# A change to a kernel

A Trainium2 kernel in raw Bass. Each change is traced through the code before it is run; then its result is given, and at the end why.

## The inputs

From the reference program:

~~~python
kernel_name = 'mk_lm_tower_d4_tok_ids768_r4_a88902'
~~~

The reference program's inputs, by name, type and shape:

~~~text
x: int32 [16, 128]
L0_tok_token_emb_table: float32 [119547, 192]
L0_tok_token_type_emb_table: float32 [2, 192]
L0_tok_full_position_emb_table: float32 [128, 192]
L0_attn_Wq: float32 [192, 192]
L0_attn_bq: float32 [192]
L0_attn_Wk: float32 [192, 192]
L0_attn_bk: float32 [192]
L0_attn_Wv: float32 [192, 192]
L0_attn_bv: float32 [192]
L0_ffn_router_w: float32 [16, 192]
L0_ffn_w1: float32 [192, 3072]
L0_ffn_w2: float32 [3072, 192]
L1_attn_norm_w: float32 [192]
L1_attn_norm_b: float32 [192]
L1_attn_in_w: float32 [768, 192]
L1_attn_conv_w: float32 [384, 4]
L1_attn_conv_b: float32 [384]
L1_attn_xproj_w: float32 [44, 384]
L1_attn_dt_w: float32 [384, 12]
L1_attn_dt_b: float32 [384]
L1_attn_A_log: float32 [384, 16]
L1_attn_D: float32 [384]
L1_attn_out_w: float32 [192, 384]
L1_ffn_Wr: float32 [8, 192]
L1_ffn_W1: float32 [8, 768, 192]
L1_ffn_b1: float32 [8, 768]
L1_ffn_W2: float32 [8, 192, 768]
L1_ffn_b2: float32 [8, 192]
L1_ffn_sW1: float32 [768, 192]
L1_ffn_sb1: float32 [768]
L1_ffn_sW2: float32 [192, 768]
L1_ffn_sb2: float32 [192]
L2_attn_w_qkv: float32 [576, 192]
L2_attn_b_qkv: float32 [576]
L2_attn_w_proj: float32 [192, 192]
L2_attn_b_proj: float32 [192]
L2_ffn_P: float32 [8, 192, 16]
L2_ffn_C: float32 [8, 64, 16]
L2_ffn_W1: float32 [8, 64, 16, 32]
L2_ffn_b1: float32 [8, 64, 32]
L2_ffn_W2: float32 [8, 64, 32, 16]
L2_ffn_b2: float32 [8, 64, 16]
L2_ffn_G1: float32 [128, 64]
L2_ffn_g1b: float32 [64]
L2_ffn_G2: float32 [64, 192]
L2_ffn_g2b: float32 [192]
L3_attn_w_qkv: float32 [192, 2304]
L3_attn_scale: float32 [12]
L3_attn_w_out: float32 [768, 192]
L3_attn_b_out: float32 [192]
L3_ffn_switch_w: float32 [192, 8]
L3_ffn_switch_b: float32 [8]
L3_ffn_w1: float32 [8, 192, 768]
L3_ffn_b1: float32 [8, 768]
L3_ffn_w2: float32 [8, 768, 192]
L3_ffn_b2: float32 [8, 192]
~~~

## The kernel

This version passes the check below. Parts that the changes do not touch are left out, as marked.

~~~python
from contextlib import ExitStack
import concourse.bass as bass
from concourse import mybir
F32 = mybir.dt.float32
BF16 = mybir.dt.bfloat16
I32 = mybir.dt.int32
U32 = mybir.dt.uint32
U8 = mybir.dt.uint8
I16 = mybir.dt.int16
BF16_ONE = 0x3F80
ALU = mybir.AluOpType
ACT = mybir.ActivationFunctionType
AX = mybir.AxisListType
P = 128
NB = 16
D = 192
DC = 96
NG = 4
GS = NB // NG
GT = GS * P
T = NB * P
# ... lines 22 to 28 left out
    def round(self, i, per_round, before=0):
# ... lines 30 to 32 left out
    def end_round(self, before=0):
# ... lines 34 to 37 left out
    def step(self, ins):
        self.n += 1
        ins.then_inc(self.sem, 1)
        self.eng.wait_ge(self.sem, self.base + self.n)
class Stage:
# ... lines 43 to 52 left out
    def sb(self, name, shape, dt=F32):
        return self.ctx.enter_context(self.nc.sbuf_tensor(f"{self.name}_{name}", shape, dt))
    def psum(self, name, shape, dt=F32):
        return self.ctx.enter_context(self.nc.psum_tensor(f"{self.name}_{name}", shape, dt))
# ... lines 57 to 61 left out
def along(ap, axis, shape):
    return ap.unsqueeze(axis).to_broadcast(shape)
def embed_stage(nc, m, a):
    with Stage(nc, "emb") as s:
# ... lines 66 to 71 left out
        earlier = s.sb("earlier", [P, P])
# ... lines 73 to 79 left out
        counts = s.psum("counts", [P, 512])
        q_ps = [s.psum(f"q_ps{i}", [P, NW], BF16) for i in range(2)]
        row_ps = s.psum("row_ps", [P, 2, 512])
# ... lines 83 to 90 left out
        def _(sp):
# ... lines 92 to 96 left out
            sp.dma_start(m.ident[:], a["ident"]).then_inc(consts_in, 16)
# ... lines 98 to 127 left out
        def _(act):
            act.wait_ge(consts_in, 80)
            act.wait_ge(q_scaled, 1)
            for k in range(WC):
                nc.scalar.activation(q_diag[:, k, :], m.ident[0:DC, 0:DC], ACT.Copy, scale=q_scale[:, k:k + 1])\
                    .then_inc(q_diags, 1)
            act.wait_ge(q_turns, 1)
            for c in range(2):
                last = nc.scalar.activation(q_turned[:, c, :], q_ps[c][0:DC, :], ACT.Copy)
            last.then_inc(q_kept, 1)
            act.wait_ge(q_rows, 1)
            nc.scalar.activation(q_row[:].rearrange("p (n t) -> p n t", n=2), row_ps[:, :, 0:4 * DC], ACT.Copy)\
                .then_inc(q_kept, 1)
            act.wait_ge(seg_split, 1)
            for b in range(NB):
                last = nc.scalar.activation(second[:, b, :], types[:, 1, :], ACT.Copy, scale=seg_is[:, 1, b:b + 1])
            last.then_inc(second_ready, 1)
        @block.vector
        def _(v):
# ... lines 147 to 151 left out
            c.step(nc.vector.tensor_reduce(q_max[:], q_w[:], AX.X, ALU.max, apply_absolute_value=True))
# ... lines 153 to 155 left out
            c.step(nc.vector.tensor_tensor(q_w[:], q_w[:], along(q_inv[:], 2, full), ALU.mult))
            v.wait_ge(consts_in, 80)
            c.step(nc.vector.tensor_copy(m.bf_ident[:], m.ident[:]))
# ... lines 159 to 189 left out
        c.step(nc.vector.scalar_tensor_tensor(p, p, 1.0 / inverse, x, ALU.add, ALU.mult))
    c.step(nc.vector.tensor_scalar(bits, n, float(1 << 23), float(127 << 23), ALU.mult, ALU.add))
    c.step(nc.vector.scalar_tensor_tensor(x, p, 1.0, bits.bitcast(F32), ALU.add, ALU.mult))
def norm_stage(nc, m, a, name, src=None, router=None, n_routes=0, affine=None, add_src=False, ahead=(), gate=None,
               wide=None, tail=None):
    src = m.h if src is None else src
    HB, RING = NB // 2, 3
    with Stage(nc, name) as s:
        stats = s.sb("stats", [P, NB, 6])
        mean, apart, shifted = (s.sb(n, [P, NB]) for n in ("mean", "apart", "shifted"))
        var = s.sb("var", [P, NB])
# ... lines 201 to 214 stand in the diff
            gate.tiles(s, HB)
        block = s.block()
        def half(k):
            return slice(k * HB, (k + 1) * HB)
        @block.sync
        def _(sp):
            if router is not None:
                sp.dma_start(wr[:], a[router]).then_inc(w_in, 16)
            if affine is not None:
                sp.dma_start(gain[:], a[affine[0]]).then_inc(w_in, 16)
                sp.dma_start(shift[:], a[affine[1]]).then_inc(w_in, 16)
            if gate is not None and gate.bias:
# ... lines 227 to 230 left out
        def _(v):
            c = Chain(v, dve)
            def spread(k):
# ... lines 234 to 240 left out
                c.step(nc.vector.tensor_tensor(apart[:, at], even, odd, ALU.subtract))
# ... lines 242 to 246 left out
                v.sem_inc(var_ready, 1)
                c.step(nc.vector.tensor_scalar(mean[:, at], mean[:, at], 0.5, None, ALU.mult))
            def scales(k):
                at = half(k)
                v.wait_ge(std_ready, k + 1)
                c.step(nc.vector.reciprocal(rstd[:, at], std[:, at]))
                if affine is None:
                    newton_steps(nc, c, rstd[:, at], var[:, at], std[:, at])
                c.step(nc.vector.scalar_tensor_tensor(shifted[:, at], mean[:, at], -1.0, rstd[:, at], ALU.mult, ALU.mult))
                v.sem_inc(scaled, 1)
            def rows(g):
# ... lines 258 to 261 left out
                if affine is not None:
                    x = m.xn[:, at]
                    c.step(last)
                    v.wait_ge(act_rows, g + 1)
                    c.step(nc.vector.tensor_tensor(x, x, along(gain[:], 1, [P, GS, D]), ALU.mult))
                    last = nc.vector.tensor_tensor(x, x, along(shift[:], 1, [P, GS, D]), ALU.add)
                last.then_inc(rows_ready, 1)
            for k in range(2):
                spread(k)
            for k in range(2):
                scales(k)
                if affine is not None and k == 0:
# ... lines 274 to 276 left out
            if gate is not None:
# ... lines 278 to 280 left out
                for k in range(2):
                    v.wait_ge(logits_kept, (k + 1) * NG // 2)
                    gate.steps(nc, c, m, half(k))
            if tail is not None:
                tail(v)
        @block.tensor
        def _(pe):
            def turn(g):
                pe.wait_ge(rows_ready, g + 1)
                pe.wait_ge(act_rows, g + 1)
                if g >= RING:
                    pe.wait_ge(cols_ready, g - RING + 1)
                for t in range(g * GS, (g + 1) * GS):
                    at, x = slice(t % GS * P, (t % GS + 1) * P), m.xn[:, t, :]
                    bank = turned[g % RING]
                    if wide is None:
                        for c in range(2):
                            last = nc.tensor.transpose(bank[0:DC, c, at], x[:, c * DC:(c + 1) * DC], m.ident[:])
                    else:
# ... lines 300 to 331 stand in the diff
                nc.scalar.activation(std[:, half(k)], var[:, half(k)], ACT.Sqrt).then_inc(std_ready, 1)
            def keep_cols(g):
                act.wait_ge(turned_ready, g + 1)
                if wide is None:
                    nc.scalar.activation(m.xt[:, :, g * GT:(g + 1) * GT], turned[g % RING][0:DC], ACT.Copy)\
                        .then_inc(cols_ready, 1)
                else:
                    cols = slice(g * GT, (g + 1) * GT)
                    nc.scalar.activation(wide[:, 0, cols], turned[g % RING][:, 0], ACT.Copy)
                    for row in (0, D - P):
                        last = nc.scalar.activation(wide[row:row + D - P, 1, cols], turned[g % RING][0:D - P, 1],
                                                    ACT.Copy)
                    last.then_inc(cols_ready, 1)
            def rows(g):
                act.wait_ge(scaled, g * GS // HB + 1)
                for t in range(g * GS + GS // 2, (g + 1) * GS):
                    last = nc.scalar.activation(m.xn[:, t, :], src[:, t, :], ACT.Identity, bias=shifted[:, t:t + 1],
                                                scale=rstd[:, t:t + 1])
                last.then_inc(act_rows, 1)
            for k in range(2):
                root(k)
            rows(0)
            for g in range(NG):
                if g + 1 < NG:
# ... lines 356 to 363 stand in the diff
    with Stage(nc, name) as s:
        stats = s.sb("stats", [P, NB, 6])
        mean, apart, shifted, var, std, rstd, plain, second, std2, rstd2 = (
            s.sb(n, [P, NB]) for n in "mean apart shifted var std rstd plain second std2 rstd2".split())
        y = s.sb("y", [P, NB, D])
        gain = s.sb("gain", [P, D])
        shift = s.sb("shift", [P, D])
        turned = [s.psum(f"turned{i}", [P, 2, 512]) for i in range(RING)]
        names = "w_in dve var_ready std_ready scaled second_ready std2_ready y_rows act_rows rows_ready turned_ready cols_ready"
        (w_in, dve, var_ready, std_ready, scaled, second_ready, std2_ready, y_rows, act_rows, rows_ready, turned_ready,
         cols_ready) = (s.sem(n) for n in names.split())
# ... lines 375 to 386 left out
        def _(pool):
            for g in range(NG):
                pool.wait_ge(y_rows, g + 1)
                pool.wait_ge(act_rows, g + 1)
                nc.gpsimd.tensor_tensor(m.h[:, group(g)], m.h[:, group(g)], y[:, group(g)], ALU.add)
        @block.vector
        def _(v):
            c = Chain(v, dve)
            def spread(k):
# ... lines 396 to 400 left out
                c.step(nc.vector.tensor_tensor(apart[:, at], even, odd, ALU.subtract))
# ... lines 402 to 407 left out
                v.sem_inc(var_ready, 1)
                c.step(nc.vector.tensor_scalar(mean[:, at], mean[:, at], 0.5, None, ALU.mult))
            def first_scales(k):
                at = half(k)
                v.wait_ge(std_ready, k + 1)
# ... lines 413 to 415 left out
                v.sem_inc(scaled, 1)
# ... lines 417 to 425 left out
            def second_rows(g):
                v.wait_ge(y_rows, g + 1)
                v.wait_ge(act_rows, g + 1)
# ... lines 429 to 433 left out
                nc.vector.tensor_tensor(x, x, along(shift[:], 1, [P, GS, D]), ALU.add).then_inc(rows_ready, 1)
# ... lines 435 to 449 left out
        def _(pe):
            for g in range(NG):
                pe.wait_ge(rows_ready, g + 1)
                if g >= RING:
                    pe.wait_ge(cols_ready, g - RING + 1)
                for t in range(g * GS, (g + 1) * GS):
                    at, x = slice(t % GS * P, (t % GS + 1) * P), m.xn[:, t, :]
                    for c in range(2):
                        last = nc.tensor.transpose(turned[g % RING][0:DC, c, at], x[:, c * DC:(c + 1) * DC], m.ident[:])
                last.then_inc(turned_ready, 1)
        @block.scalar
        def _(act):
            def rows(g):
                act.wait_ge(scaled, g * GS // HB + 1)
# ... lines 464 to 466 left out
                last.then_inc(act_rows, 1)
            for k in range(2):
                act.wait_ge(var_ready, k + 1)
                nc.scalar.activation(std[:, half(k)], var[:, half(k)], ACT.Sqrt).then_inc(std_ready, 1)
# ... lines 471 to 476 left out
            for g in range(NG):
                act.wait_ge(turned_ready, g + 1)
                nc.scalar.activation(m.xt[:, :, g * GT:(g + 1) * GT], turned[g % RING][0:DC], ACT.Copy)\
                    .then_inc(cols_ready, 1)
class Gate:
# ... lines 482 to 484 left out
    def tiles(self, s, n):
# ... lines 486 to 488 left out
        self.e, self.rank, self.whole, self.part = (s.sb(x, [P, n, E]) for x in ("e", "rank", "whole", "part"))
# ... lines 490 to 492 left out
    def rank_steps(self, nc, c, vals):
# ... lines 494 to 502 left out
        c.step(nc.vector.tensor_reduce(self.rank[:], self.work[:], AX.X, ALU.add))
    def steps(self, nc, c, m, at):
        E, full = self.E, [P, self.n, self.E]
        lg, share, top_v, e, rank = m.logits[:, at, 0:E], m.gate[:, at, 0:E], self.top_v, self.e, self.rank
        if self.bias:
            c.step(nc.vector.tensor_tensor(lg, lg, along(self.bias_sb[:], 1, full), ALU.add))
        c.step(nc.vector.tensor_reduce(top_v[:], lg, AX.X, ALU.max))
        c.step(nc.vector.tensor_tensor(e[:], lg, along(top_v[:], 2, full), ALU.subtract))
        if not self.soft_first:
            self.rank_steps(nc, c, lg)
        exp_steps(nc, c, *(t[:].rearrange("p t e -> p (t e)") for t in (e, self.whole, self.part, self.bits)))
        if self.soft_first:
            c.step(nc.vector.tensor_reduce(top_v[:], e[:], AX.X, ALU.add))
            c.step(nc.vector.reciprocal(top_v[:], top_v[:]))
            c.step(nc.vector.tensor_tensor(e[:], e[:], along(top_v[:], 2, full), ALU.mult))
# ... lines 518 to 522 left out
        if self.keep_probs:
            c.step(nc.vector.tensor_reduce(m.prob_max[:, at], e[:], AX.X, ALU.max))
            c.step(nc.vector.tensor_copy(m.chosen[:, at], rank[:]))
        else:
            c.step(nc.vector.tensor_reduce(top_v[:], share, AX.X, ALU.add))
            c.step(nc.vector.reciprocal(top_v[:], top_v[:]))
            c.step(nc.vector.tensor_tensor(share, share, along(top_v[:], 2, full), ALU.mult))
class Loads:
    pass
def experts_stage(nc, m, a, name, tiles, func, w1_sb, w2_sb, w_in, wide, gate):
# ... lines 533 to 536 left out
    REST = D - P
    with Stage(nc, name) as s:
        ht = [s.sb(f"ht{i}", [P, GT]) for i in range(NHT)]
        up = [s.psum(f"up{i}", [P, 512]) for i in range(NUP)]
        dn = [s.psum(f"dn{i}", [P, GS, 256]) for i in range(2)]
# ... lines 542 to 553 left out
        def _(pe):
            def up_products(g, p):
                cols = slice(g * GT, (g + 1) * GT)
                for f in (2 * p, 2 * p + 1):
# ... lines 558 to 560 left out
                    nc.tensor.matmul(up[k % NUP][:], w1_sb[:, 0, f, :], wide[:, 0, cols], start=True, stop=False)
                for f in (2 * p, 2 * p + 1):
                    rows = slice(REST * (f % 2), REST * (f % 2 + 1))
                    nc.tensor.matmul(up[(g * NT + f) % NUP][:], w1_sb[rows, 1, f, :], wide[rows, 1, cols],
# ... lines 565 to 894 left out
def retention_stage(nc, m, w, scratch):
    ends = [sum(RET_GROUPS[:i + 1]) - 1 for i in range(len(RET_GROUPS))]
    with Stage(nc, "ret") as s:
        wq, wk, wkv, bq, bk, bkv, decay, mean_w, w_in = (w.wq, w.wk, w.wkv, w.bq, w.bk, w.bkv, w.decay, w.mean_w,
                                                          w.w_in)
# ... lines 900 to 930 left out
        def _(pe):
# ... lines 932 to 981 left out
            def variances(i):
# ... lines 983 to 985 left out
                nc.tensor.matmul(o_ps[:, 432:432 + n], mean_w[:], rsq[:].rearrange("p b h -> p (b h)")[:, 0:n],
                                 start=True, stop=True).then_inc(var_ready, 1)
# ... lines 988 to 1005 left out
        def _(act):
# ... lines 1007 to 1015 left out
            def roots(i):
                act.wait_ge(eps_added, i + 1)
                n = RET_GROUPS[i]
                nc.scalar.activation(std[:, 0:n], var[:, 0:n], ACT.Sqrt).then_inc(std_ready, 1)
            def keep_turned(b):
                act.wait_ge(ot_ready, b + 1)
                act.wait_ge(o_ready, b)
                nc.scalar.activation(turned_o[:], sc[:, 0:HG, HG * P:], ACT.Copy).then_inc(ot_kept, 1)
# ... lines 1024 to 1033 left out
        def _(v):
# ... lines 1035 to 1054 left out
            def sums(i):
                n = RET_GROUPS[i]
                v.wait_ge(o_added, ends[i] + 1)
                nc.vector.tensor_reduce(rs[:, 0:n], o[:, batches(i)], AX.X, ALU.add).then_inc(rs_ready, 1)
            def centre(i):
                n = RET_GROUPS[i]
                heads = [P, n, H0, HD0]
                x, part = o[:, batches(i)], sq[:, 0:n]
# ... lines 1063 to 1068 left out
                nc.vector.tensor_reduce(rsq[:, 0:n], part, AX.X, ALU.add).then_inc(rsq_ready, 1)
            def scaled(i):
                n = RET_GROUPS[i]
                heads = [P, n, H0, HD0]
                x = o[:, batches(i)]
                spread = o_ps[:, 432:432 + n * H0].rearrange("p (b h) -> p b h", h=H0)
                v.wait_ge(var_ready, i + 1)
                nc.vector.tensor_scalar(var[:, 0:n], spread, LN_EPS, None, ALU.add).then_inc(eps_added, 1)
                v.wait_ge(std_ready, i + 1)
                c.step(nc.vector.reciprocal(inv[:, 0:n], std[:, 0:n]))
                newton_steps(nc, c, inv[:, 0:n], var[:, 0:n], std[:, 0:n])
                nc.vector.tensor_tensor(x, x, along(inv[:, 0:n], 3, heads), ALU.mult).then_inc(normed, 1)
# ... lines 1081 to 1112 left out
def switch_stage(nc, m, a):
    with Stage(nc, "sw") as s:
# ... lines 1115 to 1124 left out
        wide = s.sb("wide", [P, NB * D])
# ... lines 1126 to 1146 left out
        REST = D - P
# ... lines 1148 to 1198 left out
        def _(pe):
            nc.tensor.transpose(col_ps[0:NB, 0:P], m.prob_max[:], m.ident[:]).then_inc(turned, 1)
# ... lines 1201 to 1221 left out
            def up_products(e):
                pe.wait_ge(kept_x, e + 1)
                for p in range(F7 // 2):
# ... lines 1225 to 1230 left out
                    for k in pair:
                        part = slice(REST * (k % 2), REST * (k % 2 + 1))
# ... lines 1233 to 1254 left out
        def _(act):
            act.wait_ge(turned, 1)
            nc.scalar.activation(p_col[:], col_ps[0:NB, 0:P], ACT.Copy).then_inc(copied, 1)
# ... lines 1258 to 1267 left out
        def _(v):
# ... lines 1269 to 1323 left out
            def keep_o(e):
# ... lines 1325 to 1327 left out
                nc.vector.tensor_tensor(o[e % 2][:], dn[0:SLOT_P, 0:SLOT_T, 0:D],
                                        along(b2[0:SLOT_P, e, :], 1, [SLOT_P, SLOT_T, D]), ALU.add).then_inc(o_ready, 1)
# ... lines 1330 to 1369 left out
    def step(self, ins):
        self.need(self.mark(ins))
# ... lines 1372 to 1388 left out
def split_w1(nc, v, w, h):
    x, part = w.w1[:, h], [p[:, h] for p in w.w1_part]
    base = 3 * h
    v.wait_ge(w.w1_in[h], 16)
    nc.vector.tensor_copy(part[0], x).then_inc(w.split_own, 1)
    v.wait_ge(w.split_own, base + 1)
    nc.vector.tensor_tensor(x, x, part[0], ALU.subtract).then_inc(w.split_own, 1)
    v.wait_ge(w.split_own, base + 2)
    nc.vector.tensor_copy(part[1], x).then_inc(w.split_own, 1)
    v.wait_ge(w.split_own, base + 3)
    nc.vector.tensor_tensor(part[2], x, part[1], ALU.subtract).then_inc(w.w1_split, 1)
def codes_stage(nc, m, a, w):
    with Stage(nc, "cod") as s:
# ... lines 1402 to 1452 left out
        def _(sp):
# ... lines 1454 to 1466 left out
            def bring_gates(g, k):
# ... lines 1468 to 1470 left out
                sp.dma_start(wide_gates[:, step % GRING].rearrange("p j t -> p (j t)"),
                             along(m.gate_scratch[g % 2, k // HT, k % HT].rearrange("e j t -> e (j t)"), 0,
                                   [SH, ET, QD * GT])).then_inc(gates_in[step % GRING], 16)
# ... lines 1474 to 1487 left out
        def _(pe):
# ... lines 1489 to 1561 left out
            def down(step):
# ... lines 1563 to 1637 left out
        def _(act):
# ... lines 1639 to 1641 left out
            def keep_first(n, dst, src):
                act.wait_ge(first_ready, n + 1)
                nc.scalar.activation(dst, src(first_bank[n % len(first_bank)]), ACT.Copy).then_inc(first_kept, 1)
# ... lines 1645 to 1652 left out
            def high_z(g):
                nc.scalar.activation(z_part[0][:], z, ACT.Copy).then_inc(z_high, 1)
            def mid_z(g):
                act.wait_ge(z_rest_ready, g + 1)
                nc.scalar.activation(z_part[1][:], z_rest, ACT.Copy).then_inc(z_mid, 1)
# ... lines 1658 to 1660 left out
            def high_w(g, t):
                act.wait_ge(weighted, GS * g + t + 1)
                nc.scalar.activation(part_of(0, t), by_block(t), ACT.Copy).then_inc(w_high, 1)
            def mid_w(g, t):
                act.wait_ge(w_rest, GS * g + t + 1)
                nc.scalar.activation(part_of(1, t), by_block(t), ACT.Copy).then_inc(w_mid, 1)
            def keep_comb(n):
# ... lines 1668 to 1670 left out
                nc.scalar.activation(comb_t[:, n % 2, :], comb[:], ACT.Copy).then_inc(comb_kept, 1)
# ... lines 1672 to 1745 left out
        def _(v):
# ... lines 1747 to 1749 left out
            def rest_z(g):
# ... lines 1751 to 1753 left out
                nc.vector.tensor_tensor(z_rest, z, z_part[0][:], ALU.subtract).then_inc(z_rest_ready, 1)
            def low_z(g):
                v.wait_ge(z_mid, g + 1)
                nc.vector.tensor_tensor(z_part[2][:], z_rest, z_part[1][:], ALU.subtract).then_inc(z_low, 1)
# ... lines 1758 to 1761 left out
            def shift(g, t):
# ... lines 1763 to 1765 left out
                nc.vector.tensor_tensor(ex[:, cols, :], lg[:, cols, :], along(best[:, cols, 0], 2, full),
                                        ALU.subtract).then_inc(shifted, 1)
# ... lines 1768 to 1789 left out
            def rest_w(g, t):
                v.wait_ge(w_high, GS * g + t + 1)
                nc.vector.tensor_tensor(by_block(t), by_block(t), part_of(0, t), ALU.subtract).then_inc(w_rest, 1)
            def low_w(g, t):
                v.wait_ge(w_mid, GS * g + t + 1)
                nc.vector.tensor_tensor(part_of(2, t), by_block(t), part_of(1, t), ALU.subtract).then_inc(w_low, 1)
# ... lines 1796 to 1806 left out
            def add_out(g, i):
                n = tail_turn(g) + 1 + i
                v.wait_ge(misc_ready, n + 1)
                at = m.h[:, g * GS + 2 * i:g * GS + 2 * i + 2, :].rearrange("p t d -> p (t d)")
                nc.vector.tensor_tensor(at, at, misc[:, 0:2 * D], ALU.add).then_inc(misc_kept, 1)
# ... lines 1812 to 1834 left out
            nc.vector.tensor_tensor(b2_part[2][:], b2, b2_part[1][:], ALU.subtract).then_inc(b2_ready, 1)
# ... lines 1836 to 1913 left out
def mamba_stage(nc, m, w):
    NIT = ROUNDS_M * DS
    with Stage(nc, "mam") as s:
        in_w, conv_w, conv_b, xproj, dt_w, dt_b = w.in_w, w.conv_w, w.conv_b, w.xproj, w.dt_w, w.dt_b
        decay, skip, out_w, pick, w_in = w.decay, w.skip, w.out_w, w.pick, w.w_in
# ... lines 1919 to 2135 left out
        def _(act):
            def keep_pre(c, bank, ready, kept, n):
                act.wait_ge(ready, n + 1)
                nc.scalar.activation(u_pre[:, c, :, PAD:PAD + P], by_seq(bank), ACT.Copy).then_inc(kept, 1)
# ... lines 2140 to 2142 left out
            def keep_dbl(r, bank, ready, kept, n):
                act.wait_ge(ready, n + 1)
                nc.scalar.activation(dbl[:], bank, ACT.Copy).then_inc(dbl_kept, 1)
                nc.scalar.activation(c_part[r % 2][:], bank[0:CP, :], ACT.Copy).then_inc(kept, 1)
# ... lines 2147 to 2150 left out
            def mid_c(r):
                act.wait_ge(c_rest_ready, r + 1)
                rows = slice(C_ROWS[2], CP)
                nc.scalar.activation(c_mid[rows, :], c_rest[rows, :], ACT.Copy)
                rows = slice(C_ROWS[1], C_ROWS[2])
                nc.scalar.activation(c_part[r % 2][rows, :], c_rest[rows, :], ACT.Copy).then_inc(c_mid_ready, 1)
# ... lines 2157 to 2216 left out
        def _(v):
# ... lines 2218 to 2229 left out
            def weight(it):
# ... lines 2231 to 2233 left out
                nc.vector.tensor_tensor(x, x, along(c_ps[:], 1, [P, FAR, MT]), ALU.mult).then_inc(weighted, 1)
# ... lines 2235 to 2245 left out
            def add_out(g, i, n):
                v.wait_ge(misc_ready, n + 1)
                at = m.h[:, g * MS + 2 * i:g * MS + 2 * i + 2, :].rearrange("p t d -> p (t d)")
                nc.vector.scalar_tensor_tensor(at, misc[:, 0:2 * D], 0.5, at, ALU.mult, ALU.add)\
                    .then_inc(misc_kept, 1)
# ... lines 2251 to 2257 left out
            for r in range(ROUNDS_M):
                for n in range(DS):
# ... lines 2260 to 2275 left out
                    if r and r % 2 == 0 and 11 <= n < 13:
                        add_out(r // 2 - 1, n - 11, uses_before(r) + OUT_USE + n - 11)
            finish(ROUNDS_M - 1)
            for i in range(2):
                add_out(MG - 1, i, uses_before(ROUNDS_M) + i)
# ... lines 2281 to 2289 left out
        w.w_in = s.sem("w_in")
# ... lines 2291 to 2301 left out
BAR = 1.0e30
NRING = 3
NVAL = 4
def attention_stage(nc, m, a, w):
    BH = 3
    with Stage(nc, "att") as s:
        wq, wk, wv, wo, bo, scale, diag, w_in = w.wq, w.wk, w.wv, w.wo, w.bo, w.scale, w.diag, w.w_in
# ... lines 2309 to 2311 left out
        neg = [s.sb(f"neg{i}", [P, H3, P]) for i in range(NRING)]
        se = [s.sb(f"se{i}", [P, P]) for i in range(NRING)]
        probs = [s.sb(f"probs{i}", [P, H3, P]) for i in range(2)]
        down = [s.sb(f"down{i}", [P, H3]) for i in range(2)]
        total = [s.sb(f"total{i}", [P, H3]) for i in range(2)]
        part = [s.sb(f"part{i}", [P, H3]) for i in range(2)]
# ... lines 2318 to 2321 left out
        wide = s.psum("wide", [P, 4, 512])
        narrow = s.psum("narrow", [P, 2, 512])
        out_ps = s.psum("out_ps", [P, 512])
        se_ps = s.psum("se_ps", [P, 512])
        names = ("bo_added turned_sign q_ready qk_copied v_ready v_copied sc_ready dots_ready searched lifted exped "
                 "parted probs_ready pt_ready pt_copied ot_ready ot_copied out_ready out_kept out_added dve").split()
        (bo_added, turned_sign, q_ready, qk_copied, v_ready, v_copied, sc_ready, dots_ready, searched, lifted, exped,
         parted, probs_ready, pt_ready, pt_copied, ot_ready, ot_copied, out_ready, out_kept, out_added, dve) = (
# ... lines 2330 to 2334 left out
        heads = [P, H3, P]
# ... lines 2336 to 2341 left out
        def _(pool):
            c = Chain(pool, pool_own)
            def logits(b):
                pool.wait_ge(searched, b + 1)
                if b >= 2:
                    pool.wait_ge(pt_ready, b - 1)
                x, cut = probs[b % 2][:], neg[b % NRING][:]
                nc.gpsimd.tensor_tensor(x, along(se[b % NRING][:], 1, heads), cut, ALU.subtract).then_inc(plain, 1)
            def bar(b):
                x, cut = probs[b % 2][:], neg[b % NRING][:]
                pool.wait_ge(plain, b + 1)
                c.step(nc.gpsimd.tensor_scalar(cut, cut, -BAR, -BIG, ALU.min, ALU.max))
                c.step(nc.gpsimd.tensor_scalar(cut, cut, BAR, 1.1, ALU.add, ALU.mult))
                nc.gpsimd.tensor_tensor(x, x, cut, ALU.add).then_inc(barred, 1)
            def add_out(b):
# ... lines 2357 to 2367 stand in the diff
        def _(pe):
            def q_and_k(b):
                at = slice(b * P, (b + 1) * P)
                pe.wait_ge(dots_ready, b)
                if b > 3:
                    pe.wait_ge(pt_copied, b - 3)
                for n, wqk in enumerate((wq, wk)):
                    for i in range(HP):
                        for c in range(2):
                            last = nc.tensor.matmul(wide[:, 2 * n + i // BH, (i % BH) * P:(i % BH + 1) * P],
                                                    wqk[:, c, i * P:(i + 1) * P], m.xt[:, c, at],
                                                    start=(c == 0), stop=(c == 1))
                last.then_inc(q_ready, 1)
            def values(b):
# ... lines 2382 to 2385 left out
                for n in range(2):
                    for c in range(2):
                        last = nc.tensor.matmul(narrow[:, n, 0:BH * P], m.xt[:, c, at],
                                                wv[:, c, n * BH * P:(n + 1) * BH * P], start=(c == 0), stop=(c == 1))
                last.then_inc(v_ready, 1)
            def dots(b):
                pe.wait_ge(qk_copied, b + 1)
                for n in range(4):
                    nc.tensor.matmul(wide[:, n, 0:BH * P], m.ident[:], diag[:].rearrange("p i t -> p (i t)"),
                                     start=True, stop=False)
                for i in range(HP):
                    for j in range(2):
                        rows = slice(HD3 * j, HD3 * (j + 1))
                        nc.tensor.matmul(wide[:, 2 * j + i // BH, (i % BH) * P:(i % BH + 1) * P],
# ... lines 2400 to 2403 left out
            def turn(b):
                pe.wait_ge(probs_ready, b + 1)
                pe.wait_ge(dots_ready, min(b + 4, NB))
                for n in range(H3):
                    last = nc.tensor.transpose(wide[:, n // BH, (n % BH) * P:(n % BH + 1) * P], probs[b % 2][:, n, :],
                                               m.ident[:])
                last.then_inc(pt_ready, 1)
# ... lines 2411 to 2446 left out
        def _(act):
            def keep_qkv(b):
                act.wait_ge(q_ready, b + 1)
                for i in range(HP):
                    nc.scalar.activation(q[:, i, :], wide[:, i // BH, (i % BH) * P:(i % BH + 1) * P], ACT.Copy,
                                         scale=scale[:, i:i + 1])
                nc.scalar.activation(k_sb[:].rearrange("p (n i) t -> p n (i t)", n=2), wide[:, 2:4, 0:BH * P],
                                     ACT.Copy).then_inc(qk_copied, 1)
                act.wait_ge(v_ready, b + 1)
                nc.scalar.activation(val[b % NVAL][:].rearrange("p (n t) -> p n t", n=2), narrow[:, :, 0:BH * P],
                                     ACT.Copy).then_inc(v_copied, 1)
            def keep_dots(b):
                act.wait_ge(sc_ready, b + 1)
                if b >= NRING:
                    act.wait_ge(lifted, b - NRING + 1)
                nc.scalar.activation(se[b % NRING][:], se_ps[:, 0:P], ACT.Copy, scale=-1.0 / H3)
                nc.scalar.activation(neg[b % NRING][:].rearrange("p (n i) t -> p n (i t)", n=4), wide[:, :, 0:BH * P],
                                     ACT.Copy).then_inc(dots_ready, 1)
            def exponents(b):
                x = probs[b % 2]
                act.wait_ge(lifted, b + 1)
                for n in range(H3):
                    last = nc.scalar.activation(x[:, n, :], x[:, n, :], ACT.Exp, bias=down[b % 2][:, n:n + 1],
                                                accum_out=total[b % 2][:, n:n + 1])
                last.then_inc(exped, 1)
            def normalise(b):
                x = probs[b % 2]
                act.wait_ge(parted, b + 1)
                for n in range(H3):
                    last = nc.scalar.activation(x[:, n, :], x[:, n, :], ACT.Copy, scale=part[b % 2][:, n:n + 1])
                last.then_inc(probs_ready, 1)
            def keep_turned(b):
                act.wait_ge(pt_ready, b + 1)
                nc.scalar.activation(pt[:].rearrange("p (n i) t -> p n (i t)", n=4), wide[:, :, 0:BH * P], ACT.Copy)\
                    .then_inc(pt_copied, 1)
            def keep_mixed(b):
                act.wait_ge(ot_ready, b + 1)
                nc.scalar.activation(ot[:].rearrange("p (n i) t -> p n (i t)", n=2), narrow[:, :, 0:BH * P],
                                     ACT.Copy).then_inc(ot_copied, 1)
            def keep_row(b):
                act.wait_ge(out_ready, b + 1)
                act.wait_ge(out_added, b)
                nc.scalar.activation(out_row[:], out_ps[:, 0:D], ACT.Copy).then_inc(out_kept, 1)
# ... lines 2490 to 2493 left out
                if b < 2:
                    keep_dots(b)
            for b in range(NB + 1):
                if b + 2 < NB:
                    keep_dots(b + 2)
                if b:
                    keep_turned(b - 1)
                    keep_mixed(b - 1)
                if b < NB:
                    exponents(b)
                if b:
# ... lines 2505 to 2511 stand in the diff
            c = Chain(v, dve)
            def highest(b):
                v.wait_ge(barred, b + 1)
                nc.vector.tensor_reduce(down[b % 2][:], probs[b % 2][:], AX.X, ALU.max, negate=True).then_inc(lifted, 1)
# ... lines 2516 to 2521 stand in the diff
            for b in range(NB):
                v.wait_ge(dots_ready, b + 1)
                if b:
                    v.wait_ge(searched, b)
                cut = neg[b % NRING]
                for r in range(ROUNDS):
                    v.sem_inc(apart, 1)
                    for n in range(H3):
                        last = nc.vector.max(top[:, n, :], cut[:, n, :])
                    c.step(last)
                    if b and r == ROUNDS - 1:
                        invert(b - 1)
                    v.sem_inc(apart, 1)
                    for n in range(H3):
                        rev = cut[:, n, ::-1]
                        last = nc.vector.match_replace(rev, top[:, n, :], rev, -BIG)
                    if r < ROUNDS - 1:
                        c.step(last)
                        if b and r == 1:
# ... lines 2541 to 2548 stand in the diff
        w.wq, w.wk, w.wv = (s.sb(n, [DC, 2, H3 * HD3]) for n in ("wq", "wk", "wv"))
        w.wo, w.bo = s.sb("wo", [P, HP, D]), s.sb("bo", [P, D])
        w.scale, w.diag = s.sb("scale", [P, HP]), s.sb("diag", [P, 3, P])
        w.w_in = s.sem("w_in")
        norm_stage(nc, m, a, "n6", ahead=[
            (x[:], n, w.w_in) for x, n in ((w.wq, "A_wq"), (w.wk, "A_wk"), (w.wv, "A_wv"), (w.wo, "A_wo"), (w.bo, "A_bo"),
                                           (w.scale, "A_scale"), (w.diag, "A_diag"))])
        attention_stage(nc, m, a, w)
QEPS, QMAX = 1.1920929e-07, 127.0
NQ8, NW = 3 * D, 4 * D
# ... lines 2559 to 2568 left out
def quant_steps(nc, c, out, x, inv, work):
    if inv is None:
# ... lines 2571 to 2575 left out
def quant_qkv_stage(nc, m, a, z):
    N, NACC = NQ8 // 2, 3
    with Stage(nc, "qq") as s:
# ... lines 2579 to 2582 left out
        xt = [s.sb(f"xt{i}", [DC, 2, P], BF16) for i in range(2)]
# ... lines 2584 to 2586 left out
        t_ps = [s.psum(f"t_ps{i}", [P, 1024], BF16) for i in range(2)]
        acc = [s.psum(f"acc{i}", [P, 2, 512]) for i in range(NACC)]
# ... lines 2589 to 2598 left out
        def _(pe):
# ... lines 2600 to 2607 left out
            def products(t):
# ... lines 2609 to 2611 left out
                for n in range(2):
                    for c in range(2):
                        last = nc.tensor.matmul(acc[t % NACC][:, n, 0:N], xt[t % 2][:, c, :],
# ... lines 2615 to 2623 left out
        def _(act):
            for t in range(NB):
# ... lines 2626 to 2628 left out
                nc.scalar.activation(xt[t % 2][:].rearrange("p c t -> p (c t)"), t_ps[t % 2][0:DC, 0:2 * P], ACT.Copy)\
                    .then_inc(copied, 1)
        @block.vector
        def _(v):
            c = Chain(v, dve)
            nc.vector.tensor_reduce(x_max[:], m.xn[:], AX.XY, ALU.max, apply_absolute_value=True).then_inc(x_maxed, 1)
# ... lines 2635 to 2645 left out
            for t in range(NB):
# ... lines 2647 to 2651 left out
                if t % GS == GS - 1:
                    g = t // GS
                    c.step(nc.vector.tensor_reduce(parts[:, g], z.qkv[:, g * GS:t + 1].rearrange("p t n -> p n t"), AX.X,
                                                   ALU.max, apply_absolute_value=True))
            c.step(nc.vector.tensor_reduce(most[:], parts[:].rearrange("p g n -> p n g"), AX.X, ALU.max))
            c.step(nc.vector.tensor_tensor(most[:], most[:], z.acc_row[:], ALU.mult))
            nc.vector.tensor_reduce(all_max[:], most[:], AX.X, ALU.max).then_inc(maxed, 1)
# ... lines 2659 to 2673 left out
def quant_heads_stage(nc, m, a, z):
    NH, W = H0, HG * P
    with Stage(nc, "qh") as s:
        scaled = s.sb("scaled", [P, NQ8])
# ... lines 2678 to 2687 left out
        down = [s.sb(f"down{i}", [P, NH]) for i in range(2)]
        mx, esum, fac, cand, ok = (s.sb(n, [P, NH]) for n in ("mx", "esum", "fac", "cand", "ok"))
        shift, rnd = s.sb("shift", [P, 1]), s.sb("rnd", [P, 1])
        t_ps = s.psum("t_ps", [P, 1024], BF16)
        sc = s.psum("sc", [P, HJ, 512])
        smt_ps = s.psum("smt_ps", [P, 2, 1024], BF16)
        ctx_ps = s.psum("ctx_ps", [P, 512])
# ... lines 2695 to 2700 left out
        heads = [P, NH, P]
# ... lines 2702 to 2749 left out
        def _(act):
            def turn_qk(b):
                act.wait_ge(qkt_ready, b + 1)
                act.wait_ge(sc_ready, b)
                nc.scalar.activation(qkt[:].rearrange("p n g t -> p (n g t)"), t_ps[:, 0:2 * W], ACT.Copy)\
                    .then_inc(qkt_copied, 1)
            def lower(b):
# ... lines 2757 to 2759 left out
                for n in range(NH):
                    j, g = n // HG, n % HG
                    last = nc.scalar.activation(x[b % 2][:, n, :], sc[:, j, g * P:(g + 1) * P], ACT.Identity,
                                                bias=down[b % 2][:, n:n + 1])
# ... lines 2764 to 2779 left out
            def weights(b):
                act.wait_ge(floored, b + 1)
                act.wait_ge(smt_ready, b)
                nc.scalar.activation(flat(sm), top_byte(whole), ACT.Copy).then_inc(sm_ready, 1)
            def turn_weights(b):
                act.wait_ge(smt_ready, b + 1)
                act.wait_ge(ctx_ready, b)
                nc.scalar.activation(smt[:].rearrange("p (n k) t -> p n (k t)", n=2), smt_ps[:, :, 0:6 * P], ACT.Copy)\
                    .then_inc(smt_copied, 1)
            def keep_context(b):
                act.wait_ge(ctx_ready, b + 1)
                nc.scalar.activation(z.ctx[:, b, :], ctx_ps[:, 0:D], ACT.Copy).then_inc(ctx_kept, 1)
# ... lines 2792 to 2812 left out
        def _(v):
# ... lines 2814 to 2829 left out
            def maxima(b):
# ... lines 2831 to 2833 left out
                nc.vector.tensor_scalar(down[b % 2][:], mx[:], -1.0, -7.5, ALU.mult, ALU.add).then_inc(max_ready, 1)
# ... lines 2835 to 2848 left out
            def floors(b):
# ... lines 2850 to 2862 left out
                nc.vector.tensor_tensor(whole[:], x[b % 2][:], along(fac[:], 2, heads), ALU.mult).then_inc(floored, 1)
# ... lines 2864 to 2878 left out
def quant_out_stage(nc, m, a, z):
    with Stage(nc, "qo") as s:
# ... lines 2881 to 2889 left out
        w_in, maxed, shared, c8_ready, turned, copied, multiplied, summed, dve = (
            s.sem(n) for n in "w_in maxed shared c8_ready turned copied multiplied summed dve".split())
# ... lines 2892 to 2932 left out
        def _(v):
# ... lines 2934 to 2950 left out
            for g in range(NG):
                at = slice(g * GS, (g + 1) * GS)
                v.wait_ge(multiplied, GS * (g + 1))
                part, h = work[:, at], m.h[:, at]
# ... lines 2955 to 2970 left out
        z.b_row, z.w_in = s.sb("b_row", [P, NQ8]), s.sem("w_in")
# ... lines 2972 to 3001 left out
        for at in C_ROWS:
# ... lines 3003 to 3116 left out
    for at in C_ROWS:
# ... lines 3118 to 3142 left out
        w.w_in = s.sem("w_in")
# ... lines 3144 to 3148 left out
def s_l0ffn(nc, m, a):
    tiles = [1] * 8 + [2] * 8
    with Stage(nc, "x1w") as s:
        w1_sb, w2_sb = s.sb("w1", [P, 2, sum(tiles), P]), s.sb("w2", [P, sum(tiles), D])
        wide = s.sb("wide", [P, 2, T])
        w_in = s.sem("w_in")
# ... lines 3155 to 3186 left out
        m.xt = s.sb("xt", [DC, 2, T])
        m.ident = s.sb("ident", [P, P])
# ... lines 3189 to 3216 left out
~~~

## The check

Each version is built for the chip and then run in the instruction-level simulator with its race detector on. The run must end, and the outputs must be finite and agree with the reference within bounds. A version can fail by a data race, a semaphore race, a deadlock, NaN or inf, wrong values, a read of memory that it has not written, or a refusal by the build. The simulator fills memory that was never written with NaN and refuses most reads of bytes that still belong to an earlier tile.

## Change 1, to the kernel above

~~~diff
--- before.py
+++ after.py
@@ -201,14 +201,16 @@
         std = s.sb("std", [P, NB])
         rstd = s.sb("rstd", [P, NB])
         turned = [s.psum(f"turned{i}", [P, 2, 512]) for i in range(RING)]
-        route_ps = [s.psum(f"route_ps{i}", [P, 512]) for i in range(2)]
+        line_ps, back_ps = (s.psum(n, [P, 512]) for n in ("line_ps", "back_ps"))
         if router is not None:
             wr = s.sb("wr", [DC if wide is None else P, 2, n_routes])
+            line = s.sb("line", [n_routes, GT])
         if affine is not None:
             gain = s.sb("gain", [P, D])
             shift = s.sb("shift", [P, D])
-        names = "w_in dve var_ready std_ready scaled rows_ready act_rows turned_ready cols_ready routed logits_kept"
-        (w_in, dve, var_ready, std_ready, scaled, rows_ready, act_rows, turned_ready, cols_ready, routed,
+        names = ("w_in dve var_ready std_ready scaled rows_ready act_rows turned_ready cols_ready lined line_kept backed "
+                 "logits_kept")
+        (w_in, dve, var_ready, std_ready, scaled, rows_ready, act_rows, turned_ready, cols_ready, lined, line_kept, backed,
          logits_kept) = (s.sem(n) for n in names.split())
         bias_in = s.sem("bias_in")
         if gate is not None:
@@ -300,32 +302,49 @@
                         nc.tensor.transpose(bank[:, 0, at], x[:, 0:P], m.ident[:])
                         last = nc.tensor.transpose(bank[0:D - P, 1, at], x[:, P:D], m.ident[:])
                 last.then_inc(turned_ready, 1)
-            def routes(g):
+            def in_line(g):
                 pe.wait_ge(cols_ready, g + 1)
+                if g:
+                    pe.wait_ge(line_kept, g)
+                for c in range(2):
+                    rows_c = DC if wide is None else (P, D - P)[c]
+                    last = nc.tensor.matmul(line_ps[0:n_routes, :], wr[0:rows_c, c, :],
+                                            (m.xt if wide is None else wide)[0:rows_c, c, g * GT:(g + 1) * GT],
+                                            start=(c == 0), stop=(c == 1))
+                last.then_inc(lined, 1)
+            def turn_back(g):
+                pe.wait_ge(line_kept, g + 1)
                 if g >= 2:
                     pe.wait_ge(logits_kept, g - 1)
-                for t in range(g * GS, (g + 1) * GS):
-                    for c in range(2):
-                        at = (t % GS) * n_routes
-                        rows_c = DC if wide is None else (P, D - P)[c]
-                        last = nc.tensor.matmul(route_ps[g % 2][:, at:at + n_routes],
-                                                (m.xt if wide is None else wide)[0:rows_c, c, t * P:(t + 1) * P],
-                                                wr[0:rows_c, c, :], start=(c == 0), stop=(c == 1))
-                last.then_inc(routed, 1)
+                for t in range(GS):
+                    at = (g % 2 * GS + t) * n_routes
+                    last = nc.tensor.transpose(back_ps[:, at:at + n_routes], line[:, t * P:(t + 1) * P],
+                                               m.ident[0:n_routes, 0:n_routes])
+                last.then_inc(backed, 1)
             if router is not None:
                 pe.wait_ge(w_in, 16)
             for g in range(NG):
                 turn(g)
                 if router is not None and g:
-                    routes(g - 1)
+                    in_line(g - 1)
+                if router is not None and g >= 2:
+                    turn_back(g - 2)
             if router is not None:
-                routes(NG - 1)
+                in_line(NG - 1)
+                turn_back(NG - 2)
+                turn_back(NG - 1)
         @block.scalar
         def _(act):
+            def keep_line(g):
+                act.wait_ge(lined, g + 1)
+                if g:
+                    act.wait_ge(backed, g)
+                nc.scalar.activation(line[:], line_ps[0:n_routes, :], ACT.Copy).then_inc(line_kept, 1)
             def keep_logits(g):
-                act.wait_ge(routed, g + 1)
+                act.wait_ge(backed, g + 1)
+                at = g % 2 * GS * n_routes
                 nc.scalar.activation(m.logits[:, g * GS:(g + 1) * GS, 0:n_routes],
-                                     route_ps[g % 2][:, 0:GS * n_routes].rearrange("p (t e) -> p t e", e=n_routes),
+                                     back_ps[:, at:at + GS * n_routes].rearrange("p (t e) -> p t e", e=n_routes),
                                      ACT.Copy).then_inc(logits_kept, 1)
             def root(k):
                 act.wait_ge(var_ready, k + 1)
@@ -356,8 +375,12 @@
                     rows(g + 1)
                 keep_cols(g)
                 if router is not None and g:
-                    keep_logits(g - 1)
+                    keep_line(g - 1)
+                if router is not None and g >= 2:
+                    keep_logits(g - 2)
             if router is not None:
+                keep_line(NG - 1)
+                keep_logits(NG - 2)
                 keep_logits(NG - 1)
 def twice_normed_stage(nc, m, a, name, affine, ahead=()):
     HB, RING = NB // 2, 3
@@ -2357,11 +2380,12 @@
                 pool.wait_ge(out_kept, b + 1)
                 nc.gpsimd.tensor_tensor(m.h[:, b, :], m.h[:, b, :], out_row[:], ALU.add).then_inc(out_added, 1)
             pool.wait_ge(bo_added, 1)
-            for b in range(NB):
+            for b in range(NB - 1):
                 logits(b)
                 bar(b)
                 if b >= 2:
                     add_out(b - 2)
+            add_out(NB - 3)
             add_out(NB - 2)
             add_out(NB - 1)
         @block.tensor
@@ -2505,7 +2529,7 @@
                     keep_row(b - 1)
                 if b + 3 < NB:
                     keep_qkv(b + 3)
-                if b < NB:
+                if b + 1 < NB:
                     normalise(b)
         @block.vector
         def _(v):
@@ -2516,6 +2540,19 @@
             def invert(b):
                 v.wait_ge(exped, b + 1)
                 nc.vector.reciprocal(part[b % 2][:], total[b % 2][:]).then_inc(parted, 1)
+            def last_logits():
+                b = NB - 1
+                x, cut = probs[b % 2][:], neg[b % NRING][:]
+                v.wait_ge(searched, b + 1)
+                v.wait_ge(pt_ready, b - 1)
+                c.step(nc.vector.tensor_tensor(x, along(se[b % NRING][:], 1, heads), cut, ALU.subtract))
+                c.step(nc.vector.scalar_tensor_tensor(x, cut, BAR, x, ALU.add, ALU.min))
+                nc.vector.tensor_reduce(down[b % 2][:], x, AX.X, ALU.max, negate=True).then_inc(lifted, 1)
+            def last_normalise():
+                b = NB - 1
+                x = probs[b % 2][:]
+                v.wait_ge(parted, b + 1)
+                nc.vector.tensor_tensor(x, x, along(part[b % 2][:], 2, heads), ALU.mult).then_inc(probs_ready, 1)
             v.wait_ge(w_in, 112)
             nc.vector.tensor_scalar(scale[:], scale[:], -1.0, None, ALU.mult).then_inc(turned_sign, 1)
             nc.vector.tensor_tensor(m.h[:], m.h[:], along(bo[:], 1, [P, NB, D]), ALU.add).then_inc(bo_added, 1)
@@ -2541,8 +2578,9 @@
                             highest(b - 1)
                     else:
                         last.then_inc(searched, 1)
-            highest(NB - 1)
+            last_logits()
             invert(NB - 1)
+            last_normalise()
 def s_l3attn(nc, m, a):
     with Stage(nc, "attw") as s:
         w = Loads()
~~~

### Trace

1. Hunks in diff order.
 - Norm allocation: `route_ps` (two banks) becomes `line_ps` and `back_ps` (one bank each). `line` [n_routes, GT] is added. `routed` becomes `lined`, `line_kept` and `backed`.
 - Norm PE: `routes` becomes `in_line` (router weights stationary, 512 tokens moving) plus `turn_back` (four transposes into half of `back_ps`), with a new loop order.
 - Norm ACT: `keep_line` is added, and `keep_logits` reads half of `back_ps`. The loop and tail are changed to match.
 - Attention Pool: batches 0 to 14 only, with an extra `add_out(NB - 3)`.
 - Attention ACT: `normalise` for 0 to 14 only.
 - Attention DVE: `last_logits` and `last_normalise` for batch 15, touching `probs[1]`, `neg[0]`, `se[0]`, `down[1]`, `part[1]`, `lifted` and `probs_ready`.

2. Space and shapes. PSUM holds `turned` 3 x 2 banks plus 2, which is 8 banks as before. GT = 4*128 = 512, so `line_ps[0:n_routes, :]` is one fp32 bank. `line` adds 2 KiB per partition; the SBUF total cannot be formed from the printed lines. The matmul takes `wr[0:rows_c, c, :]` as lhsT and `[rows_c, 512]` as rhs, giving [n_routes, 512]. With `wide`, rows are 128 then 64, matching what `keep_cols` wrote. The transpose of `line[:, t*P:(t+1)*P]` with an n_routes identity gives [128, n_routes]. The operands are legal: PE reads SBUF and writes PSUM, and ACT evacuates.

3. Does `in_line` overwrite `line_ps` too early? `pe.wait_ge(line_kept, g)` makes group g wait until `keep_line(g-1)` has read it. Does `keep_line` overwrite `line` too early? `act.wait_ge(backed, g)` puts it after `turn_back(g-1)`. Both close.

4. Can the norm loop deadlock? PE trip 2 does turn(2), in_line(1), turn_back(0). ACT trip 1 does rows(2), keep_cols(1), keep_line(0). Trip 2 does rows(3), keep_cols(2), keep_line(1), keep_logits(0). In_line(1) needs cols_ready 2 and line_kept 1, both from ACT trip 1. Turn_back(0) then gives backed 1, which frees keep_line(1) and keep_logits(0). PE trip 3's turn_back(1) needs line_kept 2, from ACT trip 2. In the tail, in_line(3) needs cols_ready 4 and line_kept 3, and turn_back(2) needs line_kept 3 and logits_kept 1. Keep_line(3) needs lined 4 and backed 3. Turn_back(3) needs line_kept 4 and logits_kept 2, both available. There is no cycle.

5. Is `back_ps` safe at byte level? Group g uses half g%2. Turn_back(2) waits logits_kept 1, so half 0 has been read; turn_back(3) waits logits_kept 2, so half 1 has been read. The bytes are ordered, and DVE's gate waits on `logits_kept` at 2 and 4.

6. Is `back_ps` safe at bank level? Both halves lie in one 2 KiB bank on all 128 partitions. The Trainium skill's PSUM page says that a TensorE write and a ScalarE read on one bank and quadrant collide even at disjoint columns, and that PSUM must be guarded by bank. The old `route_ps[g % 2]` kept these two accesses in two banks.
 Consider the tail. ACT issues `keep_line(3)`, then `keep_logits(2)`, then `keep_logits(3)`. PE has finished turn_back(2), because keep_line(3) waits backed 3. Turn_back(3) waits for line_kept 4, the increment of keep_line(3), and logits_kept 2, met earlier by keep_logits(1). Keep_logits(2) waits backed 3, already met.
 The moment keep_line(3) completes, PE may write `back_ps` half 1 while ACT reads half 0 for group 2. Logits_kept 3 would order them, but turn_back(3) asks only for `g - 1` = 2. The two accesses are unordered, and they are released at almost the same time.

7. Do the earlier groups share this? Turn_back(1) waits line_kept 2 and nothing on logits_kept, while keep_logits(0) follows keep_line(1) on ACT. PE first runs turn(3), whose act_rows 4 comes from rows(3), and in_line(2), whose cols_ready 3 comes from keep_cols(2). Both precede keep_logits(0). So no semaphore orders that pair either, though the two long matmuls of in_line make overlap less likely. Turn_back(2) against keep_logits(1) is the same: line_kept 3 precedes keep_logits(1) on ACT. The tail pair in step 6 is the tight one, since nothing stands before turn_back(3) except its waits.

8. Pool loop. Trips 2 to 14 call add_out 0 to 12, and then 13, 14 and 15 follow. All sixteen run once. `barred` now stops at 15, and its only printed waiter, `highest`, now stops at b = 14. Closed.

9. DVE `last_logits`. It waits searched 16, its own last match_replace, and pt_ready 14, which is turn(13), the last reader of `probs[1]`. Turn(13) follows normalise(13) and so exponents(13), which frees `down[1]` and `part[1]` as well. `neg[0]` and `se[0]` were written by keep_dots(15), covered by dots_ready 16. Highest(14) and invert(14) run inside trip 15, so `lifted` reaches 15 and then 16 in order. The two writes of `x` are separated by `c.step`.

10. Are the values the same? The old path gives a kept entry `se - cut + 0`. The new path gives min(cut + 1e30, se - cut) = se - cut. A removed entry has cut = -BIG, and min picks about -BIG + 1e30, whose exponential is 0. The line defining BIG is left out; the old clamp at -BIG and factor 1.1 imply a value far beyond BAR. Values agree.

11. `probs_ready` now has two incrementers. ACT gives 1 to 15 and DVE gives 16. DVE's increment follows parted 16, from invert(15), which waits exped 16. ACT signals exped 16 in trip 15, after normalise(14) on its strict FIFO queue. The wait at 15 therefore cannot be met by DVE's increment. Last_normalise waits parted 16, so `part[1]` is complete. Turn(15) waits probs_ready 16, and ACT's trip 16 waits pt_ready 16. No hang arises here.

12. Weighing. The attention rewrite holds in order, counts and values. The one fault is `back_ps`: PE transposes of group g and the ACT read of group g-1 share a bank with no ordering, most tightly at turn_back(3) against keep_logits(2). The bytes are disjoint, so the forecast rests on the check treating a PSUM bank conflict as a race. It is expected to fail there first, with a smaller chance that the bank sharing goes unreported and the version passes.

Verdict before the run: it fails with a data race (chance of passing: 33 in 100).

### Result

The version failed with a data race.

~~~text
PsumBankConflict: PSUM bank conflict (core 0): PE WRITE(n1_back_ps) and the earlier Activation READ(n1_back_ps) both use PSUM bank 7, partitions 0-31, and nothing orders them: the earlier instruction is Activation instruction #164 and engine PE is only synchronized with Activation instructions through #163.
Prior Instruction I-2162 : ACT Activation wait:S[n1_backed]>=1 out=[dt.float32@held_logits_set:[[256, 128], [1, 64]]] in=[dt.float32@n1_back_ps_set:[[512, 128], [1, 64]], 0, 1, 0] func=ActivationFunctionType.Copy  update:S[n1_logits_kept]++1
Current Instruction I-2106 :  PE Matmult wait:S[n1_line_kept]>=2 out=[dt.float32@n1_back_ps_set+64:[[512, 128], [1, 16]]] in=[dt.float32@held_ident_set:[[128, 16], [1, 16]], dt.float32@n1_line_set:[[512, 16], [1, 128]]] start_tensor_calc=True stop_tensor_calc=True is_transpose=True tile_size=(32, 128) tile_position=(0, 0) 
~~~

## Trying a fix

Steps 6 and 7 found this fault. The pair is step 7's: Activation #164, waiting `n1_backed`>=1, is `keep_logits(0)`; PE's write, waiting `n1_line_kept`>=2 at offset 64 (4*16), is `turn_back(1)`. Each `turn_back(g)` with g >= 1 must wait for `logits_kept` g.

~~~diff
--- before.py
+++ after.py
@@ -315,6 +315,6 @@
             def turn_back(g):
                 pe.wait_ge(line_kept, g + 1)
-                if g >= 2:
-                    pe.wait_ge(logits_kept, g - 1)
+                if g:
+                    pe.wait_ge(logits_kept, g)
                 for t in range(GS):
                     at = (g % 2 * GS + t) * n_routes
~~~

Waiting for `logits_kept` g puts each write of `back_ps` after the previous read. The new risk is a deadlock, but `keep_logits(g - 1)` needs only `backed` g, and `keep_line(g)` ahead of it needs `lined` g + 1 and `backed` g, all issued by PE before `turn_back(g)`. The larger remaining risk is the attention rewrite, which may not have been reached; its counts and buffer reuse hold in the printed code. Chance of passing: 88 in 100.

The patched version passed the check.

The pass confirms that waiting for `logits_kept` g orders the bank accesses without a deadlock in the simulator; the patched version was not run on a chip. The patch cures the fault. It gives up overlap between a group's transposes and the copy of the group before, so the two halves of `back_ps` no longer buy any. The attention hunks ran in the same pass, but no run tested them alone.

## Why change 1 failed

The deciding rule is in the Trainium skill's PSUM page: a TensorE write and a ScalarE read on one bank and quadrant may not overlap, disjoint columns included. Before the change, `route_ps[g % 2]` gave alternate groups separate banks, so a wait sized for two buffers was enough. On a chip an actual overlap raises `PSUM_COLLISION` and can return wrong data, so the harm is real though dependent on timing (not run).

The trace in hindsight. Step 6 decided it by moving from disjoint bytes to the shared bank, and step 7 names the very pair reported. Step 12 ranked the tail pair as tightest; the check met the group 1 pair first, and both lack the same wait. Step 10 rested on the left-out value of BIG. The result settles that the check reports disjoint columns of one bank. Since the patched version leaves the attention hunks alone, its pass also supports steps 8 to 11 in the simulator.

To carry over. When two PSUM buffers are merged into parts of one bank that share a quadrant, recheck each wait by bank and quadrant: a wait sized for two buffers lets one engine write one part while another engine still reads the other.
